# A change to a kernel

A Trainium2 kernel in raw Bass. Each change is traced through the code before it is run; then its result is given, and at the end why.

## The inputs

The reference program's inputs, by name, type and shape:

~~~text
x: float32 [16, 64, 256]
ctx_1024: float32 [16, 256, 256]
L0_xattn_Wq: float32 [256, 256]
L0_xattn_Wk: float32 [256, 256]
L0_xattn_Wv: float32 [256, 256]
L0_xattn_Wo: float32 [256, 256]
L0_xattn_pre_g: float32 [256]
L0_xattn_pre_b: float32 [256]
L0_xattn_ln_g: float32 [256]
L0_xattn_ln_b: float32 [256]
L0_attn_W_qkv: float32 [256, 768]
L0_attn_b_qkv: float32 [768]
L0_attn_W_out: float32 [256, 256]
L0_attn_b_out: float32 [256]
L0_ffn_Wg: float32 [256, 8]
L0_ffn_W1: float32 [8, 256, 1024]
L0_ffn_b1: float32 [8, 1024]
L0_ffn_W2: float32 [8, 1024, 256]
L0_ffn_b2: float32 [8, 256]
~~~

## The kernel

This version passes the check below. Parts that the changes do not touch are left out, as marked.

~~~python
import numpy as np
import concourse.bass as bass
from concourse import mybir
from contextlib import ExitStack
FP32 = mybir.dt.float32
ALU = mybir.AluOpType
ACT = mybir.ActivationFunctionType
AX = mybir.AxisListType
P = 128
B, SQ, D = 16, 64, 256
SK = 256
PAIRS = B // 2
DK = D // P
XH, XD = 8, 32
EPS = 1e-5
CLIP = 10000.0
XSCALE = 1.0 / 16.0
E, FF, CAP = 8, 1024, 256
NT = PAIRS
AH, AD = 16, 16
ASCALE = 0.25
MASKED = -1e30
BF16 = mybir.dt.bfloat16
I32 = mybir.dt.int32
U32 = mybir.dt.uint32
FC = FF // P
SHIFTS = [26, 22, 18, 14, 10, 6, 2, 0]
ROUTE = {name: k + 1 for k, name in enumerate(
    ("lead", "gt_bf", "eq_bf", "eqok", "sel_bf", "slot"))}
SW_ALL = 16 * 6
ACONST = 22
FCONST = 1
def build(nc, t, h_dram, out):
    ctx = ExitStack()
    with ctx:
        def sb(name, shape, dt=FP32):
            return ctx.enter_context(nc.sbuf_tensor(name, shape, dt))
        def sem(name):
            return ctx.enter_context(nc.semaphore(name))
        def at_least(engine, s, value, start=0):
            if not isinstance(value, int) or value > 0:
                engine.wait_ge(s, value + start)
        def alone(engine):
            engine.sem_inc(passed, 1)
        bank = [ctx.enter_context(nc.psum_tensor(f"bank{i}", [P, 512], FP32)) for i in range(8)]
        wq, wk, wv, wo = (sb(n, [P, DK, D]) for n in ("wq", "wk", "wv", "wo"))
        preg, preb = sb("preg", [P, DK]), sb("preb", [P, DK])
        lng, lnb = sb("lng", [P, D]), sb("lnb", [P, D])
        ident = sb("ident", [P, P])
        minus_half = sb("minus_half", [P, 8])
        x = sb("x", [P, PAIRS, D])
        x_base = sb("x_base", [P, PAIRS, D])
        wo_out = sb("wo_out", [P, PAIRS, D])
        x_stats, x_mv = sb("x_stats", [P, PAIRS, 6]), sb("x_mv", [P, PAIRS, 2])
        x_r2 = sb("x_r2", [P, PAIRS])
        x_negmean, x_r, x_v, x_rr = (sb(n, [P, PAIRS]) for n in ("x_negmean", "x_r", "x_v", "x_rr"))
        shared = sb("shared", [P, 8, 1024])
        ctxT = [shared[:, u, :].rearrange("p (c n) -> p c n", c=DK) for u in range(2)]
        ctxN = [shared[:, 2 + u, :].rearrange("p (k n) -> p k n", k=4) for u in range(2)]
# ... lines 60 to 63 left out
        c_veps = sb("c_veps", [P, 4])
        c_rstd = sb("c_rstd", [P, 4])
        zT = shared[:, 6, :].rearrange("p (c n) -> p c n", c=DK)
        zq = sb("zq", [P, D])
        zqT = sb("zqT", [P, DK, P])
        kT = shared[:, 7, :].rearrange("p (c n) -> p c n", c=2)
        bdq = sb("bdq", [P, 2, 4, P])
        v1 = [sb(f"v1_{u}", [P, 4, XH, XD + 1]) for u in range(2)]
        mx, tmx, nmx = sb("mx", [P, XH]), sb("tmx", [P, XH]), sb("nmx", [P, XH])
        nlo, elo = sb("nlo", [P, XH]), sb("elo", [P, XH])
        prob = sb("prob", [P, XH, SK])
        probT = sb("probT", [P, XH, 2, P])
        rsum = sb("rsum", [P, XH, 1])
        o_n = sb("o_n", [P, D])
        o_stats, o_mv = sb("o_stats", [P, 6]), sb("o_mv", [P, 2])
        o_negmean, o_veps, o_rstd = sb("o_negmean", [P, 1]), sb("o_veps", [P, 1]), sb("o_rstd", [P, 1])
        zo, ong, on = sb("zo", [P, D]), sb("ong", [P, D]), sb("on", [P, D])
        onT = sb("onT", [P, DK, P])
        sw = sb("sw", [P, 3, DK, D])
        swo = sb("swo", [P, DK, D])
        bqk = sb("bqk", [P, 2, 2])
        bv, bo = sb("bv", [P, D]), sb("bo", [P, D])
        head_rows = sb("head_rows", [P, 8, SQ])
        causal = sb("causal", [P, 8, SQ], BF16)
        rep_id = sb("rep_id", [P, P], BF16)
        x2, x2b = sb("x2", [P, NT, D]), sb("x2b", [P, NT, D])
        a_stats, a_mv = sb("a_stats", [P, 6]), sb("a_mv", [P, 2])
        a_negmean, a_veps, a_rstd = sb("a_negmean", [P, 1]), sb("a_veps", [P, 1]), sb("a_rstd", [P, 1])
        z1, z1T = sb("z1", [P, D]), sb("z1T", [P, DK, P])
        sqT = sb("sqT", [P, 2, P])
        bdk = sb("bdk", [P, 2, 2, 8, SQ])
        vbd = [sb(f"vbd{u}", [P, 2, 8, 2, AD + 1]) for u in range(2)]
        amx = sb("amx", [P, AH, 1])
        aprob = sb("aprob", [P, AH, SQ])
        aprobT = sb("aprobT", [P, 8, P])
        asum = sb("asum", [P, AH, 1])
        ao, aoT = sb("ao", [P, D]), sb("aoT", [P, DK, P])
        x3 = [sb(f"x3_{u}", [P, D]) for u in range(2)]
        f_stats, f_mv = sb("f_stats", [P, 6]), sb("f_mv", [P, 2])
        f_negmean, f_veps, f_rstd = sb("f_negmean", [P, 1]), sb("f_veps", [P, 1]), sb("f_rstd", [P, 1])
        hh = [sb(f"hh{u}", [P, D]) for u in range(2)]
# ... lines 105 to 129 left out
        token = [sb(f"token{u}", [P, 2]) for u in range(2)]
        g_part = sb("g_part", [P, 2])
        g_slot = [sb(f"g_slot{u}", [P, 2]) for u in range(2)]
        tok = [[sb(f"tok{u}_{q}", [P, 1], U32) for q in range(2)] for u in range(2)]
        tok_out = [[sb(f"tok_out{u}_{q}", [P, 1], U32) for q in range(2)] for u in range(2)]
        ex = [[sb(f"ex{u}_{q}", [P, D]) for q in range(2)] for u in range(2)]
        exT = sb("exT", [P, DK, CAP])
        w1 = [shared[:, 4 * u:4 * u + 2, :].rearrange("p c n -> p (c n)").rearrange("p (c n) -> p c n", c=DK) for u in range(2)]
        w2 = [shared[:, 4 * u + 2:4 * u + 4, :].rearrange("p c n -> p (c n)").rearrange("p (c n) -> p c n", c=FC) for u in range(2)]
        b1 = sb("b1", [P, E, FC])
        b2 = [sb(f"b2_{u}", [P, D]) for u in range(2)]
        hid = sb("hid", [P, FC, CAP])
        yb = sb("yb", [P, 2, D])
        y = [[sb(f"y{u}_{q}", [P, D]) for q in range(2)] for u in range(2)]
        S = [bank[0], bank[1]]
        R = [bank[2], bank[3]]
        PT = [bank[4], bank[5]]
        O = bank[6][:, 0:XH * (XD + 1)].rearrange("p (h e) -> p h e", h=XH)
# ... lines 148 to 171 left out
        aoT_mm, aoT_set, ap_mm, x3_step, fr_set, h_set, hT_mm, hT_set, lg_mm, lg_set = (sem(n) for n in (
            "aoT_mm", "aoT_set", "ap_mm", "x3_step", "fr_set", "h_set", "hT_mm", "hT_set", "lg_mm", "lg_set"))
        x3_out = [sem(f"x3_out{u}") for u in range(2)]
        h_out = [sem(f"h_out{u}") for u in range(2)]
        fconst_set, shift_step = sem("fconst_set"), sem("shift_step")
        b1_in = sem("b1_in")
        w_ffn_in = [sem(f"w_ffn_in{u}") for u in range(2)]
        gate_set, row_mm, wg_set, base_step = sem("gate_set"), sem("row_mm"), sem("wg_set"), sem("base_step")
        search_step, votes_mm = sem("search_step"), sem("votes_mm")
        route_step, lim_mm, tie_mm, slot_mm, info_set = sem("route_step"), sem("lim_mm"), sem("tie_mm"), sem("slot_mm"), sem("info_set")
        hot_set, found_mm, found_step, exT_mm, exT_set = (sem(n) for n in (
            "hot_set", "found_mm", "found_step", "exT_mm", "exT_set"))
        ex_in = [[sem(f"ex_in{u}_{q}") for q in range(2)] for u in range(2)]
        y_out = [sem(f"y_out{q}") for q in range(2)]
        gate_col_set, info_step, zero_set = sem("gate_col_set"), sem("info_step"), sem("zero_set")
        up_mm, hid_set, down_mm, y_step = (sem(n) for n in ("up_mm", "hid_set", "down_mm", "y_step"))
        AO = bank[6][:, 0:AH * (AD + 1)].rearrange("p (h e) -> p h e", h=AH)
        LG = bank[6][:, 3 * P:4 * P]
        X = bank[7]
        passed, half_set = sem("passed"), sem("half_set")
        block = ctx.enter_context(nc.Block())
        def schedule(step, loop, after={}):
            for n in range(2):
                step(n, n % 2, n + 1, True, n > 0, True, False)
                after.get(n, lambda: None)()
            with loop(1, 3) as i:
                step(2 * i, 0, i + 1, True, True, True, True)
                step(2 * i + 1, 1, i + 2, True, True, True, True)
            after.get(NT - 3, lambda: None)()
            for n in range(NT - 2, NT):
                step(n, n % 2, (n + 1) // 2 + 1, n < NT - 1, True, False, True)
                after.get(n, lambda: None)()
        @block.sync
        def _(sp):
# ... lines 206 to 221 left out
            sp.dma_start(x[:, 0:1, :], x_pairs[:, 0:1, :]).then_inc(x0_in, 16)
            sp.dma_start(wv[:, :, :], t["wv"].rearrange("(c p) n -> p c n", p=P)).then_inc(wv_in, 16)
            load_pair(0, 0)
            sp.dma_start(x[:, 1:PAIRS, :], x_pairs[:, 1:PAIRS, :]).then_inc(x_in, 16)
            for w, n in ((wk, "wk"), (wq, "wq"), (wo, "wo")):
                sp.dma_start(w[:, :, :], t[n].rearrange("(c p) n -> p c n", p=P)).then_inc(w_in, 16)
            for w, n in ((preg, "preg"), (preb, "preb")):
                sp.dma_start(w[:, :], t[n]).then_inc(w_in, 16)
            for w, n in ((lng, "lng"), (lnb, "lnb")):
                sp.dma_start(w[:, :], t[n].rearrange("(a n) -> a n", a=1).to_broadcast([P, D])).then_inc(w_in, 16)
            load_pair(1, 1)
            with sp.Fori(0, 3) as i:
# ... lines 234 to 237 left out
            sp.dma_start(wg[:, :, :], t["wg"].rearrange("(c p) n -> p c n", p=P)).then_inc(sw_in, 16)
            sp.dma_start(bqk[:, :, :], t["bqk"]).then_inc(sw_in, 16)
            for w, n in ((bv, "bv"), (bo, "bo")):
                sp.dma_start(w[:, :], t[n].rearrange("(a n) -> a n", a=1).to_broadcast([P, D])).then_inc(sw_in, 16)
            sp.dma_start(b1[:, :, :], t["b1"]).then_inc(b1_in, 16)
            def load_expert(e, u):
                at_least(sp, y_step, 4 * (e - 1))
                alone(sp)
                sp.dma_start(w1[u][:, :, :], t["w1"][bass.ds(e, 1), :, :].rearrange("a (c p) n -> p (a c) n", p=P)).then_inc(w_ffn_in[u], 16)
                sp.dma_start(w2[u][:, :, :], t["w2"][bass.ds(e, 1), :, :].rearrange("a (c p) n -> p (a c) n", p=P)).then_inc(w_ffn_in[u], 16)
                sp.dma_start(b2[u][:, :], t["b2"][bass.ds(e, 1), :].to_broadcast([P, D])).then_inc(w_ffn_in[u], 16)
            sp.wait_ge(pv_mm, NT)
            load_expert(0, 0)
            load_expert(1, 1)
            with sp.Fori(0, NT // 2) as i:
                for u in range(2):
                    n = 2 * i + u
                    sp.wait_ge(x3_step, 4 * n + 1)
                    alone(sp)
                    sp.dma_start(out[bass.ds(n * P, P), :], x3[u][:, :]).then_inc(x3_out[u], 16)
                    sp.wait_ge(h_set, n + 1)
                    alone(sp)
                    sp.dma_start(h_dram[bass.ds(n * P, P), :], hh[u][:, :]).then_inc(h_out[u], 16)
            with sp.Fori(1, 4) as i:
                load_expert(2 * i, 0)
# ... lines 263 to 265 left out
        W_ALL = 16 * 7
        @block.tensor
        def _(pe):
            pe.sem_inc(onT_mm, 1)
            mm, tr = nc.tensor.matmul, nc.tensor.transpose
            def keys_values(m, u, half):
                for k in range(2):
                    kt = 2 * half + k
                    for c in range(DK):
                        last = mm(R[half][:, k * D:(k + 1) * D], ctxT[u][:, c, kt * P:(kt + 1) * P], wv[:, c, :],
                                  start=(c == 0), stop=(c == DK - 1))
                last.then_inc(v_mm, 1)
            def z_transpose(m, u):
                pe.wait_ge(z_set, m + 1)
                for c in range(DK):
                    for k in range(4):
                        last = tr(R[c][:, k * P:(k + 1) * P], zN[u][:, k, c * P:(c + 1) * P], ident[:, :])
                    last.then_inc(zT_mm, 1)
            def zq_transpose(m):
                pe.wait_ge(zq_set, m + 1)
                for c in range(DK):
                    last = tr(X[:, c * P:(c + 1) * P], zq[:, c * P:(c + 1) * P], ident[:, :])
                last.then_inc(zqT_mm, 1)
            def key_project(m, g):
                pe.wait_ge(zTa_set, m + 1)
                pe.wait_ge(zTv_set, m + 1)
                pe.wait_ge(v_set, 2 * m + g + 1)
                for c in range(DK):
                    last = mm(R[g][:, :], wk[:, c, g * P:(g + 1) * P], zT[:, c, :], start=(c == 0), stop=(c == DK - 1))
                last.then_inc(k_mm, 1)
# ... lines 296 to 303 left out
            def out_transpose(n):
                pe.wait_ge(on_set, n + 1)
                for c in range(DK):
                    last = tr(X[:, D + c * P:D + (c + 1) * P], on[:, c * P:(c + 1) * P], ident[:, :])
                last.then_inc(onT_mm, 1)
            def out_project(n, to):
                pe.wait_ge(onT_set, n + 1)
                for c in range(DK):
                    last = mm(to[:, 0:D], onT[:, c, :], wo[:, c, :], start=(c == 0), stop=(c == DK - 1))
                last.then_inc(wo_mm, 1)
# ... lines 314 to 402 left out
            def xattn_last():
                pe.wait_ge(wo_set, NT)
                out_transpose(NT - 1)
                out_project(NT - 1, X)
# ... lines 407 to 416 left out
            def z1_transpose(m):
                pe.wait_ge(z1_set, m + 1)
                at_least(pe, av_set, m)
                for c in range(DK):
                    last = tr(R[0][:, c * P:(c + 1) * P], z1[:, c * P:(c + 1) * P], ident[:, :])
                last.then_inc(z1T_mm, 1)
# ... lines 423 to 430 left out
            def v_project(m):
                for b in range(2):
                    for c in range(DK):
                        for r in range(2):
                            last = mm(R[0][64 * r:64 * r + 64, b * D:(b + 1) * D], z1T[:, c, 64 * b:64 * b + 64],
                                      sw[:, 2, c, :], start=(c == 0), stop=(c == DK - 1))
                last.then_inc(av_mm, 1)
# ... lines 438 to 446 left out
            def ao_project(n):
                pe.wait_ge(aoT_set, n + 1)
                for c in range(DK):
                    last = mm(X[:, 0:D], aoT[:, c, :], swo[:, c, :], start=(c == 0), stop=(c == DK - 1))
                last.then_inc(ap_mm, 1)
            def h_transpose(n, u):
                pe.wait_ge(h_set, n + 1)
                pe.wait_ge(bdk_set, min(n + 3, NT) if isinstance(n, int) else n + 3)
                for c in range(DK):
                    last = tr(R[1][:, c * P:(c + 1) * P], hh[u][:, c * P:(c + 1) * P], ident[:, :])
                last.then_inc(hT_mm, 1)
            def gate_logits(n, norms):
                pe.wait_ge(hT_set, n + 1 + 1)
                at_least(pe, ao_step, 2 * norms)
                at_least(pe, lg_set, n, 1)
                for c in range(DK):
                    last = mm(LG, wg_rep[:, c, :, :], hT[:, c, :], start=(c == 0), stop=(c == DK - 1))
                last.then_inc(lg_mm, 1)
# ... lines 465 to 472 left out
            def prob_transpose_attn(n, g):
                pe.wait_ge(aexp_set, 2 * n + g + 1)
                at_least(pe, apT_set, 2 * n)
                for k in range(4):
                    last = tr(PT[g][:, k * P:(k + 1) * P], aprob[:, 8 * g + 2 * k:8 * g + 2 * k + 2, :], ident[:, :])
                last.then_inc(apT_mm, 1)
# ... lines 479 to 501 left out
            def attn_last():
                ao_transpose(NT - 1)
                h_transpose(NT - 2, 0)
                ao_project(NT - 1)
                gate_logits(NT - 2, NT)
                h_transpose(NT - 1, 1)
                gate_logits(NT - 1, NT)
# ... lines 509 to 521 left out
            pe.wait_ge(route_step, ROUTE["lead"])
            mm(X[:, 0:E], ones_f[:, :], lead[:, :], start=True, stop=True).then_inc(lim_mm, 1)
            def marked(to, marks, start, stop):
                mm(to, upto_bf[:, :], marks[:, :, :], start=start, stop=False)
                for k in range(NT - 1):
                    last = mm(to[:, (k + 1) * E:NT * E], ones_bf[:, :],
                              marks[:, k:k + 1, :].to_broadcast([P, NT - 1 - k, E]), start=False,
                              stop=(stop and k == NT - 2))
                return last
# ... lines 531 to 534 left out
            pe.wait_ge(route_step, ROUTE["eq_bf"])
            marked(R[0][:, 0:NT * E], eq_bf, False, True).then_inc(tie_mm, 1)
            pe.wait_ge(route_step, ROUTE["sel_bf"])
            marked(R[1][:, 0:NT * E], sel_bf, True, True).then_inc(slot_mm, 1)
            def slots(e):
                pe.wait_ge(hot_set, e + 1)
                at_least(pe, found_step, 4 * e - 3)
                for q in range(2):
                    for k in range(NT):
                        last = mm(X[:, 8 * q:8 * q + 5], hot[:, k, q * P:(q + 1) * P],
                                  info[:, bass.ds(e, 1), k, :], start=(k == 0), stop=(k == NT - 1))
                last.then_inc(found_mm, 1)
            def ex_transpose(e, u, turn):
                for q in range(2):
                    pe.wait_ge(ex_in[u][q], 16 * turn)
                    for c in range(DK):
                        last = tr(bank[6][:, c * CAP + q * P:c * CAP + (q + 1) * P], ex[u][q][:, c * P:(c + 1) * P],
                                  ident[:, :])
                last.then_inc(exT_mm, 1)
            def up(e, u, fs):
                for f in fs:
                    if f % 2 == 0:
                        at_least(pe, hid_set, 8 * e - 6 + f)
                    for c in range(DK):
                        last = mm(bank[f // 2][:, (f % 2) * CAP:(f % 2 + 1) * CAP], w1[u][:, c, f * P:(f + 1) * P],
                                  exT[:, c, :], start=(c == 0), stop=(c == DK - 1))
                    if f % 2 == 1:
                        last.then_inc(up_mm, 1)
            def down(e, u, q):
                at_least(pe, y_step, 4 * e - 3 + 2 * q)
                for f in range(FC):
                    if q == 0:
                        pe.wait_ge(hid_set, FC * e + f + 1)
                    last = mm(bank[4 + q][:, 0:D], hid[:, f, q * P:(q + 1) * P], w2[u][:, f, :],
                              start=(f == 0), stop=(f == FC - 1))
                last.then_inc(down_mm, 1)
            def ffn_step(e, u, load, more, post, ahead, second):
                turn = load - u
                pe.wait_ge(exT_set, e + 1)
                pe.wait_ge(w_ffn_in[u], 48 * turn)
                up(e, u, range(0, 2))
                if more:
                    slots(e + 1)
                up(e, u, range(2, 8))
                down(e, u, 0)
                if more:
                    ex_transpose(e + 1, 1 - u, turn + u)
                down(e, u, 1)
# ... lines 583 to 587 left out
        def _(dve):
            dve.sem_inc(lg_set, 1)
            v = nc.vector
            def link(ins, s, value, apart=False):
                ins.then_inc(s, 1)
                dve.wait_ge(s, value)
                if apart:
                    alone(dve)
            def ctx_stats(m, u, load):
                dve.wait_ge(ctxN_in[u], 16 * load)
                at_least(dve, z_set, m)
                for k in range(4):
# ... lines 600 to 606 left out
            def query(m):
                at_least(dve, zqT_mm, m)
                v.tensor_scalar(zq[:, :], x[:, bass.ds(m, 1), :], x_negmean[:, bass.ds(m, 1)], x_rr[:, bass.ds(m, 1)],
                                ALU.add, ALU.mult).then_inc(zq_set, 1)
            def evac_z(m):
                dve.wait_ge(zT_mm, 2 * m + 2)
                v.tensor_scalar(zT[:, 1, :], R[1][:, :], preg[:, 1:2], preb[:, 1:2], ALU.mult, ALU.add).then_inc(zTv_set, 1)
            def evac_q(m):
                dve.wait_ge(q_mm, m + 1)
                for j in range(4):
                    last = v.tensor_copy(bdq[32 * j:32 * j + 32, :, j, :],
                                         X[32 * j:32 * j + 32, 0:D].rearrange("p (g n) -> p g n", g=2))
                last.then_inc(q_set, 1)
            def row_max(n, p):
                dve.wait_ge(s_mm, 4 * n + p + 1)
                h = slice(2 * p, 2 * p + 2)
                link(v.tensor_scalar(prob[:, h, :], S[p % 2][:, :].rearrange("p (j k) -> p j k", j=2),
                                     CLIP / XSCALE, -CLIP / XSCALE, ALU.min, ALU.max), max_step, 12 * n + 3 * p + 1)
                link(v.reduce_max(mx[:, h], prob[:, h, :], AX.X), max_step, 12 * n + 3 * p + 2)
                v.tensor_scalar(nmx[:, h], mx[:, h], -XSCALE, None, ALU.mult).then_inc(max_step, 1)
            def evac_probT(n, p):
                dve.wait_ge(pT_mm, 4 * n + p + 1)
                v.tensor_copy(probT[:, 2 * p:2 * p + 2, :, :],
                              PT[0][:, :].rearrange("p (j k n) -> p j k n", j=2, k=2)).then_inc(pT_setv, 1)
            def evac_onT(n):
                dve.wait_ge(onT_mm, n + 1 + 1)
                v.tensor_copy(onT[:, :, :], X[:, D:2 * D].rearrange("p (c n) -> p c n", c=DK)).then_inc(onT_set, 1)
            def z_out(n):
                dve.wait_ge(ro_set, n + 1)
                v.tensor_scalar(zo[:, :], o_n[:, :], o_negmean[:, :], o_rstd[:, :], ALU.add, ALU.mult).then_inc(zo_set, 1)
# ... lines 637 to 706 left out
            def z_attn(m):
                dve.wait_ge(ar_set, m + 1)
                v.tensor_scalar(z1[:, :], x2[:, bass.ds(m, 1), :], a_negmean[:, :], a_rstd[:, :],
                                ALU.add, ALU.mult).then_inc(z1_set, 1)
            def attn_max(n, g):
                dve.wait_ge(as_mm, 2 * n + g + 1)
                hs = slice(8 * g, 8 * g + 8)
                grid = S[g][:, :].rearrange("p (h k) -> p h k", h=8)
                link(v.reduce_max(amx[:, hs, :], grid, AX.X), amax_step, 4 * n + 2 * g + 1)
                v.tensor_tensor(aprob[:, hs, :], grid, amx[:, hs, :].to_broadcast([P, 8, SQ]),
                                ALU.subtract).then_inc(amax_step, 1)
# ... lines 718 to 736 left out
            def attn_norm(n):
                dve.wait_ge(apv_mm, n + 1)
                link(v.reciprocal(asum[:, :, :], AO[:, :, AD:AD + 1]), ao_step, 2 * n + 1)
                v.tensor_tensor(ao[:, :].rearrange("p (h e) -> p h e", h=AH), AO[:, :, 0:AD],
                                asum[:, :, :].to_broadcast([P, AH, AD]), ALU.mult).then_inc(ao_step, 1)
# ... lines 742 to 752 left out
            def z_ffn(n, u, sent):
                dve.wait_ge(fr_set, n + 1)
                at_least(dve, h_out[u], 16 * sent, 16)
                v.tensor_scalar(hh[u][:, :], x3[u][:, :], f_negmean[:, :], f_rstd[:, :], ALU.add, ALU.mult).then_inc(h_set, 1)
            def keep_logits(n):
                dve.wait_ge(lg_mm, n + 1)
                v.tensor_copy(gate_row[:, bass.ds(n * P, P)], LG).then_inc(lg_set, 1)
# ... lines 760 to 785 left out
            def attn_last():
                z_ffn(NT - 2, 0, 3)
                attn_residual(NT - 1, 1, 3)
                keep_logits(NT - 2)
                z_ffn(NT - 1, 1, 3)
# ... lines 791 to 822 left out
            def route(ins, name):
                link(ins, route_step, ROUTE[name])
# ... lines 825 to 837 left out
            def one_hot(e):
                for k in range(NT):
                    last = v.tensor_scalar(hot[:, k, :], slot_ids[:, :], slot[:, k, bass.ds(e, 1)], None, ALU.is_equal)
                last.then_inc(hot_set, 1)
            def find(e, u):
                dve.wait_ge(found_mm, e + 1)
                link(v.tensor_copy(found[:, :, :], X[:, 0:16].rearrange("p (q c) -> p q c", q=2)[:, :, 0:5]),
                     found_step, 4 * e + 1)
                for q in range(2):
                    last = v.tensor_tensor(tok[u][q][:, :], found[:, q, 0:1], found[:, q, 1:2], ALU.add)
                last.then_inc(found_step, 1)
                v.tensor_tensor(token[u][:, :], found[:, :, 0], found[:, :, 1], ALU.add)
                link(v.tensor_tensor(g_part[:, :], found[:, :, 2], found[:, :, 3], ALU.add), found_step, 4 * e + 3)
                v.tensor_tensor(g_slot[u][:, :], g_part[:, :], found[:, :, 4], ALU.add).then_inc(found_step, 1)
            def evac_exT(e):
                dve.wait_ge(exT_mm, e + 1)
                v.tensor_copy(exT[:, :, :], bank[6][:, :].rearrange("p (c n) -> p c n", c=DK)).then_inc(exT_set, 1)
            def expert_out(e, u, q):
                at_least(dve, y_out[q], 16 * (e - 1))
                if not isinstance(e, int) or e > 1:
                    alone(dve)
                v.tensor_copy(tok_out[u][q][:, :], token[u][:, q:q + 1])
                dve.wait_ge(down_mm, 2 * e + q + 1)
                link(v.tensor_tensor(yb[:, q, :], bank[4 + q][:, 0:D], b2[u][:, :], ALU.add), y_step, 4 * e + 2 * q + 1)
                v.tensor_scalar(y[u][q][:, :], yb[:, q, :], g_slot[u][:, q:q + 1], None, ALU.mult).then_inc(y_step, 1)
            def ffn_step(e, u, load, more, post, ahead, second):
                if more:
                    find(e + 1, 1 - u)
                if ahead:
                    one_hot(e + 2)
                dve.wait_ge(w_ffn_in[u], 48 * (load - u))
                expert_out(e, u, 0)
                if more:
                    evac_exT(e + 1)
                expert_out(e, u, 1)
            one_hot(0)
            dve.wait_ge(info_set, 1)
            find(0, 0)
            one_hot(1)
            evac_exT(0)
            schedule(ffn_step, dve.Fori)
        @block.scalar
        def _(act):
# ... lines 881 to 883 left out
            def exps(n, p):
                act.wait_ge(max_step, 12 * n + 3 * p + 3)
                for j in range(2):
                    h = 2 * p + j
                    last = a.activation(prob[:, h, :], prob[:, h, :], ACT.Exp,
                                        bias=nmx[:, h:h + 1], scale=XSCALE)
                last.then_inc(exp_set, 1)
            def evac_v(m, u, half):
                act.wait_ge(v_mm, 2 * m + half + 1)
                at_least(act, pv_mm, m - 1)
                a.copy(v1[u][:, 2 * half:2 * half + 2, :, 0:XD],
                       R[half][:, :].rearrange("p (k h e) -> p k h e", k=2, h=XH)).then_inc(v_set, 1)
            def evac_k(m, g):
                act.wait_ge(k_mm, 2 * m + g + 1)
                a.copy(kT[:, g, :], R[g][:, :]).then_inc(k_set, 1)
            def evac_z(m):
                act.wait_ge(zT_mm, 2 * m + 1)
                a.activation(zT[:, 0, :], R[0][:, :], ACT.Identity, bias=preb[:, 0:1], scale=preg[:, 0:1]).then_inc(zTa_set, 1)
                act.wait_ge(zqT_mm, m + 1)
                for c in range(DK):
                    last = a.activation(zqT[:, c, :], X[:, c * P:(c + 1) * P], ACT.Identity, bias=preb[:, c:c + 1],
                                        scale=preg[:, c:c + 1])
                last.then_inc(zqT_set, 1)
            def evac_probT(n, p):
                act.wait_ge(pT_mm, 4 * n + p + 1)
                a.copy(probT[:, 2 * p:2 * p + 2, :, :],
                       PT[1][:, :].rearrange("p (j k n) -> p j k n", j=2, k=2)).then_inc(pT_seta, 1)
            def evac_wo(n, bank_):
                act.wait_ge(wo_mm, n + 1)
                a.copy(wo_out[:, bass.ds(n, 1), :], bank_[:, 0:D].rearrange("p (a n) -> p a n", a=1)).then_inc(wo_set, 1)
            def xattn_first():
                evac_v(0, 0, 0)
                evac_v(0, 0, 1)
                act.wait_ge(w_in, W_ALL)
                evac_z(0)
                evac_k(0, 0)
                evac_k(0, 1)
# ... lines 921 to 944 left out
            def gelus(first, last_):
                act.wait_ge(wo_set, last_ + 1)
                for n in range(first, last_):
                    a.activation(wo_out[:, n, :], wo_out[:, n, :], ACT.Gelu).then_inc(gelu_set, 1)
            def evac_z1T(m):
                act.wait_ge(z1T_mm, m + 1)
                a.copy(z1T[:, :, :], R[0][:, 0:D].rearrange("p (c n) -> p c n", c=DK)).then_inc(z1T_set, 1)
            def evac_sq(m):
                act.wait_ge(qk_mm, m + 1)
                for g in range(2):
                    last = a.activation(sqT[:, g, :], R[1][:, g * P:(g + 1) * P], ACT.Identity, bias=bqk[:, 0, g:g + 1])
                last.then_inc(sqT_set, 1)
            def attn_exp(n, g):
                act.wait_ge(amax_step, 4 * n + 2 * g + 2)
                hs = slice(8 * g, 8 * g + 8)
                a.activation(aprob[:, hs, :], aprob[:, hs, :], ACT.Exp, scale=ASCALE).then_inc(aexp_set, 1)
            def evac_aoT(n):
                act.wait_ge(aoT_mm, n + 1)
                a.copy(aoT[:, :, :], X[:, 0:D].rearrange("p (c n) -> p c n", c=DK)).then_inc(aoT_set, 1)
            def evac_hT(n):
                act.wait_ge(hT_mm, n + 1)
                a.copy(hT[:, :, :], R[1][:, 0:D].rearrange("p (c n) -> p c n", c=DK)).then_inc(hT_set, 1)
            def evac_aprobT(n, g):
                act.wait_ge(apT_mm, 2 * n + g + 1)
                a.copy(aprobT[:, 4 * g:4 * g + 4, :], PT[g][:, :].rearrange("p (k n) -> p k n", k=4)).then_inc(apT_set, 1)
            def attn_step(n, u, load, proj, post, ahead, second):
                if second:
                    evac_hT(n - 2)
# ... lines 973 to 982 left out
            def attn_last():
                act.wait_ge(lg_set, NT - 2 + 1)
                a.activation(gate_row[:, 0:(NT - 2) * P], gate_row[:, 0:(NT - 2) * P], ACT.Sigmoid)
                act.sem_inc(passed, 1)
                evac_aoT(NT - 1)
                evac_hT(NT - 2)
                evac_hT(NT - 1)
# ... lines 990 to 994 left out
            upper = gate_row[:, :].bitcast(BF16).rearrange("p (n h) -> p n h", h=2)[:, :, 1]
            act.wait_ge(lg_set, NT - 1 + 1)
            a.activation(gate_row[:, (NT - 2) * P:(NT - 1) * P], gate_row[:, (NT - 2) * P:(NT - 1) * P],
                         ACT.Sigmoid).then_inc(gate_set, 1)
            act.wait_ge(gate_set, 1)
            a.copy(gate_hi[:, 0:(NT - 1) * P], upper[:, 0:(NT - 1) * P])
            act.wait_ge(lg_mm, NT)
            a.activation(gate_row[:, (NT - 1) * P:NT * P], LG, ACT.Sigmoid).then_inc(gate_set, 1)
            act.wait_ge(gate_set, 2)
            a.copy(gate_hi[:, (NT - 1) * P:NT * P], upper[:, (NT - 1) * P:NT * P]).then_inc(gate_set, 1)
            act.wait_ge(b1_in, 16)
            with act.Fori(0, E) as e:
                for f in range(FC):
                    if f % 2 == 0:
                        act.wait_ge(up_mm, 4 * e + f // 2 + 1)
                    a.activation(hid[:, f, :], bank[f // 2][:, (f % 2) * CAP:(f % 2 + 1) * CAP], ACT.Gelu,
                                 bias=b1[:, bass.ds(e, 1), f]).then_inc(hid_set, 1)
        @block.gpsimd
        def _(pool):
            g = nc.gpsimd
            g.memset(minus_half[:, :], -0.5).then_inc(half_set, 1)
            aconst = [0]
            def link(ins, s, value):
                ins.then_inc(s, 1)
                pool.wait_ge(s, value)
            def z_ctx(m, u):
                pool.wait_ge(cstat_set, m + 1)
                link(g.tensor_tensor(c_rstd[:, :], c_veps[:, :], minus_half[:, 0:4], ALU.pow), p_step, m + 1)
                at_least(pool, zT_mm, 2 * m - 2)
# ... lines 1024 to 1028 left out
            def rstd_out(n):
                pool.wait_ge(o_step, 5 * n + 5)
                g.tensor_tensor(o_rstd[:, :], o_veps[:, :], minus_half[:, 0:1], ALU.pow).then_inc(ro_set, 1)
            def norm_out(n):
                pool.wait_ge(zo_set, n + 1)
                at_least(pool, onT_mm, n, 1)
                link(g.tensor_tensor(ong[:, :], zo[:, :], lng[:, :], ALU.mult), on_step, n + 1)
                link(g.tensor_tensor(on[:, :], ong[:, :], lnb[:, :], ALU.add), on_set, n + 1)
                g.tensor_tensor(x_base[:, bass.ds(n, 1), :], x[:, bass.ds(n, 1), :],
                                on[:, :].rearrange("p (a n) -> p a n", a=1), ALU.add).then_inc(xb_set, 1)
            def query_rstd(first, last_, turn):
                pool.wait_ge(x_step, 3 * turn + 3)
                done = 5 * turn
                c = slice(first, last_)
# ... lines 1043 to 1063 left out
                def fill(buf, value):
                    g.memset(buf, value).then_inc(aconst_set, 1)
                    aconst[0] += 1
                    pool.wait_ge(aconst_set, aconst[0])
                def pick(buf, compare, base_, pattern, channel, value):
                    g.affine_select(out=buf, in_=buf, compare_op=compare, fill=value, base=base_, pattern=pattern,
                                    channel_multiplier=channel).then_inc(aconst_set, 1)
                    aconst[0] += 1
                    pool.wait_ge(aconst_set, aconst[0])
# ... lines 1073 to 1110 left out
            def link_pow(dst, src, ready, value, done):
                pool.wait_ge(ready, value)
                g.tensor_tensor(dst[:, :], src[:, :], minus_half[:, 0:1], ALU.pow).then_inc(done, 1)
            def bias_residual(m):
                g.tensor_tensor(x2b[:, bass.ds(m, 1), :], x2[:, bass.ds(m, 1), :],
                                bo[:, :].rearrange("p (a n) -> p a n", a=1), ALU.add).then_inc(x2b_set, 1)
            def attn_step(n, u, load, proj, post, ahead, second):
                if ahead:
                    link_pow(a_rstd, a_veps, a_step, 4 * n + 12, ar_set)
                    bias_residual(n + 2)
                if post:
                    link_pow(f_rstd, f_veps, x3_step, 4 * n, fr_set)
            def attn_last():
                link_pow(f_rstd, f_veps, x3_step, 4 * NT, fr_set)
# ... lines 1125 to 1130 left out
            def part(ins, value):
                link(ins, info_step, value)
            pool.wait_ge(gate_col_set, 1)
            view = info[:, :, :, :].rearrange("p e t c -> p t e c")
            part(g.tensor_copy(view[:, :, :, 2], gate[:, :, :]), 1)
            part(g.tensor_tensor(g_rest[:, :, :], gate[:, :, :], view[:, :, :, 2], ALU.subtract), 2)
            part(g.tensor_copy(view[:, :, :, 3], g_rest[:, :, :]), 3)
            g.tensor_tensor(view[:, :, :, 4], g_rest[:, :, :], view[:, :, :, 3], ALU.subtract).then_inc(info_set, 1)
            def gather(e, u):
                pool.wait_ge(found_step, 4 * e + 2)
                at_least(pool, exT_mm, e - 1)
                alone(pool)
                for q in range(2):
                    g.indirect_dma_start(ex[u][q][:, :], None, h_dram[:, :],
                                         bass.IndirectOffsetOnAxis(ap=tok[u][q][:, :], axis=0)).then_inc(ex_in[u][q], 16)
            def scatter(e, u):
                for q in range(2):
                    at_least(pool, y_out[q], 16 * e)
                for q in range(2):
                    pool.wait_ge(y_step, 4 * e + 2 * q + 2)
                    alone(pool)
                    g.indirect_dma_start(out[:, :], bass.IndirectOffsetOnAxis(ap=tok_out[u][q][:, :], axis=0), y[u][q][:, :],
                                         None, compute_op=ALU.add).then_inc(y_out[q], 16)
            for u in range(2):
                pool.wait_ge(h_out[u], 16 * NT // 2 + 16)
                pool.wait_ge(x3_out[u], 16 * NT // 2 + 16)
            gather(0, 0)
            gather(1, 1)
            scatter(0, 0)
            with pool.Fori(0, 3) as i:
                gather(2 * i + 2, 0)
                scatter(2 * i + 1, 1)
                gather(2 * i + 3, 1)
                scatter(2 * i + 2, 0)
            scatter(7, 1)
def kernel(**inputs):
    import numpy as _np
    import concourse.bacc as _bacc
    from concourse import mybir as _mybir
    from concourse.bass_utils import run_bass_kernel_spmd as _run
    a = {k: _np.asarray(v) for k, v in inputs.items()}
    ctx = a["ctx_1024"].reshape(B * SK, D)
    heads = a["L0_attn_W_qkv"].reshape(D, AH, 3, AD)
    head_b = a["L0_attn_b_qkv"].reshape(AH, 3, AD)
    laid = {
        "x": a["x"].reshape(B * SQ, D), "ctx": ctx, "ctxT": ctx.T,
        "wq": a["L0_xattn_Wq"], "wk": a["L0_xattn_Wk"], "wv": a["L0_xattn_Wv"], "wo": a["L0_xattn_Wo"],
        "preg": a["L0_xattn_pre_g"].reshape(DK, P).T, "preb": a["L0_xattn_pre_b"].reshape(DK, P).T,
        "lng": a["L0_xattn_ln_g"], "lnb": a["L0_xattn_ln_b"],
        "sw": heads.transpose(2, 0, 1, 3).reshape(3, D, D), "swo": a["L0_attn_W_out"],
        "bqk": head_b.transpose(1, 0, 2).reshape(3, 2, P)[:2].transpose(2, 0, 1),
        "bv": head_b[:, 2].reshape(D), "bo": a["L0_attn_b_out"],
        "wg": a["L0_ffn_Wg"], "w1": a["L0_ffn_W1"], "w2": a["L0_ffn_W2"],
        "b1": a["L0_ffn_b1"].reshape(E, FC, P).transpose(2, 0, 1), "b2": a["L0_ffn_b2"],
    }
    nc = _bacc.Bacc("TRN2", target_bir_lowering=False, num_devices=1)
    arrays, t = {}, {}
    for name, arr in laid.items():
        arr = _np.ascontiguousarray(arr)
        arrays[f"in_{name}"] = arr
        t[name] = nc.dram_tensor(f"in_{name}", arr.shape, _mybir.dt.from_np(arr.dtype), kind="ExternalInput").ap()
    h_dram = nc.dram_tensor("h_dram", (B * SQ, D), FP32, kind="Internal").ap()
    out = nc.dram_tensor("out_0", (B * SQ, D), FP32, kind="ExternalOutput").ap()
    build(nc, t, h_dram, out)
    r = _run(nc, [arrays], core_ids=[0])
    return r.results[0]["out_0"].reshape(B, SQ, D)
~~~

## The check

Each version is built for the chip and then run in the instruction-level simulator with its race detector on. The run must end, and the outputs must be finite and agree with the reference within bounds. A version can fail by a data race, a semaphore race, a deadlock, NaN or inf, wrong values, a read of memory that it has not written, or a refusal by the build. The simulator fills memory that was never written with NaN and refuses most reads of bytes that still belong to an earlier tile.

## Change 1, to the kernel above

~~~diff
--- before.py
+++ after.py
@@ -21,6 +21,7 @@
 ASCALE = 0.25
 MASKED = -1e30
 BF16 = mybir.dt.bfloat16
+F32R = mybir.dt.float32r
 I32 = mybir.dt.int32
 U32 = mybir.dt.uint32
 FC = FF // P
@@ -43,14 +44,22 @@
         def alone(engine):
             engine.sem_inc(passed, 1)
         bank = [ctx.enter_context(nc.psum_tensor(f"bank{i}", [P, 512], FP32)) for i in range(8)]
-        wq, wk, wv, wo = (sb(n, [P, DK, D]) for n in ("wq", "wk", "wv", "wo"))
         preg, preb = sb("preg", [P, DK]), sb("preb", [P, DK])
         lng, lnb = sb("lng", [P, D]), sb("lnb", [P, D])
         ident = sb("ident", [P, P])
         minus_half = sb("minus_half", [P, 8])
-        x = sb("x", [P, PAIRS, D])
-        x_base = sb("x_base", [P, PAIRS, D])
-        wo_out = sb("wo_out", [P, PAIRS, D])
+        with ExitStack() as early:
+            def first(name, shape):
+                return early.enter_context(nc.sbuf_tensor(name, shape, FP32))
+            arena = first("arena", [P, 9, 2048])
+            wq, wk, wv, wo = (first(n, [P, DK, D]) for n in ("wq", "wk", "wv", "wo"))
+            bdq = first("bdq", [P, 2, 4, P])
+            v1 = [first(f"v1_{u}", [P, 4, XH, XD + 1]) for u in range(2)]
+        w1_h, w1_l, w2_h, w2_l = ([sb(f"w{k}_{u}", [P, c, 2048 // c], F32R) for u in range(2)]
+                                  for k, c in (("1_h", DK), ("1_l", DK), ("2_h", FC), ("2_l", FC)))
+        hid = sb("hid", [P, FC, CAP])
+        hid_h, hid_l = (sb(n, [P, FC, CAP], F32R) for n in ("hid_h", "hid_l"))
+        x, x_base, wo_out = (arena[:, k, :].rearrange("p (n d) -> p n d", n=PAIRS) for k in range(3))
         x_stats, x_mv = sb("x_stats", [P, PAIRS, 6]), sb("x_mv", [P, PAIRS, 2])
         x_r2 = sb("x_r2", [P, PAIRS])
         x_negmean, x_r, x_v, x_rr = (sb(n, [P, PAIRS]) for n in ("x_negmean", "x_r", "x_v", "x_rr"))
@@ -67,12 +76,10 @@
         zq = sb("zq", [P, D])
         zqT = sb("zqT", [P, DK, P])
         kT = shared[:, 7, :].rearrange("p (c n) -> p c n", c=2)
-        bdq = sb("bdq", [P, 2, 4, P])
-        v1 = [sb(f"v1_{u}", [P, 4, XH, XD + 1]) for u in range(2)]
         mx, tmx, nmx = sb("mx", [P, XH]), sb("tmx", [P, XH]), sb("nmx", [P, XH])
         nlo, elo = sb("nlo", [P, XH]), sb("elo", [P, XH])
-        prob = sb("prob", [P, XH, SK])
-        probT = sb("probT", [P, XH, 2, P])
+        prob = arena[:, 5, :].rearrange("p (h k) -> p h k", h=XH)
+        probT = arena[:, 6, :].rearrange("p (h k n) -> p h k n", h=XH, k=2)
         rsum = sb("rsum", [P, XH, 1])
         o_n = sb("o_n", [P, D])
         o_stats, o_mv = sb("o_stats", [P, 6]), sb("o_mv", [P, 2])
@@ -86,16 +93,16 @@
         head_rows = sb("head_rows", [P, 8, SQ])
         causal = sb("causal", [P, 8, SQ], BF16)
         rep_id = sb("rep_id", [P, P], BF16)
-        x2, x2b = sb("x2", [P, NT, D]), sb("x2b", [P, NT, D])
+        x2, x2b = (arena[:, k, :].rearrange("p (n d) -> p n d", n=NT) for k in (3, 4))
         a_stats, a_mv = sb("a_stats", [P, 6]), sb("a_mv", [P, 2])
         a_negmean, a_veps, a_rstd = sb("a_negmean", [P, 1]), sb("a_veps", [P, 1]), sb("a_rstd", [P, 1])
         z1, z1T = sb("z1", [P, D]), sb("z1T", [P, DK, P])
         sqT = sb("sqT", [P, 2, P])
-        bdk = sb("bdk", [P, 2, 2, 8, SQ])
+        bdk = arena[:, 7, :].rearrange("p (g b h k) -> p g b h k", g=2, b=2, h=8)
         vbd = [sb(f"vbd{u}", [P, 2, 8, 2, AD + 1]) for u in range(2)]
         amx = sb("amx", [P, AH, 1])
-        aprob = sb("aprob", [P, AH, SQ])
-        aprobT = sb("aprobT", [P, 8, P])
+        aprob = arena[:, 8, 0:1024].rearrange("p (h k) -> p h k", h=AH)
+        aprobT = arena[:, 8, 1024:2048].rearrange("p (k n) -> p k n", k=8)
         asum = sb("asum", [P, AH, 1])
         ao, aoT = sb("ao", [P, D]), sb("aoT", [P, DK, P])
         x3 = [sb(f"x3_{u}", [P, D]) for u in range(2)]
@@ -133,12 +140,11 @@
         tok = [[sb(f"tok{u}_{q}", [P, 1], U32) for q in range(2)] for u in range(2)]
         tok_out = [[sb(f"tok_out{u}_{q}", [P, 1], U32) for q in range(2)] for u in range(2)]
         ex = [[sb(f"ex{u}_{q}", [P, D]) for q in range(2)] for u in range(2)]
-        exT = sb("exT", [P, DK, CAP])
+        exT_h, exT_l = (sb(n, [P, DK, CAP], F32R) for n in ("exT_h", "exT_l"))
         w1 = [shared[:, 4 * u:4 * u + 2, :].rearrange("p c n -> p (c n)").rearrange("p (c n) -> p c n", c=DK) for u in range(2)]
         w2 = [shared[:, 4 * u + 2:4 * u + 4, :].rearrange("p c n -> p (c n)").rearrange("p (c n) -> p c n", c=FC) for u in range(2)]
         b1 = sb("b1", [P, E, FC])
         b2 = [sb(f"b2_{u}", [P, D]) for u in range(2)]
-        hid = sb("hid", [P, FC, CAP])
         yb = sb("yb", [P, 2, D])
         y = [[sb(f"y{u}_{q}", [P, D]) for q in range(2)] for u in range(2)]
         S = [bank[0], bank[1]]
@@ -176,6 +182,9 @@
         fconst_set, shift_step = sem("fconst_set"), sem("shift_step")
         b1_in = sem("b1_in")
         w_ffn_in = [sem(f"w_ffn_in{u}") for u in range(2)]
+        b2_in = [sem(f"b2_in{u}") for u in range(2)]
+        w1h_set, w1l_set, w2h_set, w2l_set, hidh_set, hidl_set, exh_set = (sem(n) for n in (
+            "w1h_set", "w1l_set", "w2h_set", "w2l_set", "hidh_set", "hidl_set", "exh_set"))
         gate_set, row_mm, wg_set, base_step = sem("gate_set"), sem("row_mm"), sem("wg_set"), sem("base_step")
         search_step, votes_mm = sem("search_step"), sem("votes_mm")
         route_step, lim_mm, tie_mm, slot_mm, info_set = sem("route_step"), sem("lim_mm"), sem("tie_mm"), sem("slot_mm"), sem("info_set")
@@ -241,11 +250,15 @@
                 sp.dma_start(w[:, :], t[n].rearrange("(a n) -> a n", a=1).to_broadcast([P, D])).then_inc(sw_in, 16)
             sp.dma_start(b1[:, :, :], t["b1"]).then_inc(b1_in, 16)
             def load_expert(e, u):
+                at_least(sp, w1l_set, e - 1)
+                alone(sp)
+                sp.dma_start(w1[u][:, :, :], t["w1"][bass.ds(e, 1), :, :].rearrange("a (c p) n -> p (a c) n", p=P)).then_inc(w_ffn_in[u], 16)
+                at_least(sp, w2l_set, e - 1)
+                alone(sp)
+                sp.dma_start(w2[u][:, :, :], t["w2"][bass.ds(e, 1), :, :].rearrange("a (c p) n -> p (a c) n", p=P)).then_inc(w_ffn_in[u], 16)
                 at_least(sp, y_step, 4 * (e - 1))
                 alone(sp)
-                sp.dma_start(w1[u][:, :, :], t["w1"][bass.ds(e, 1), :, :].rearrange("a (c p) n -> p (a c) n", p=P)).then_inc(w_ffn_in[u], 16)
-                sp.dma_start(w2[u][:, :, :], t["w2"][bass.ds(e, 1), :, :].rearrange("a (c p) n -> p (a c) n", p=P)).then_inc(w_ffn_in[u], 16)
-                sp.dma_start(b2[u][:, :], t["b2"][bass.ds(e, 1), :].to_broadcast([P, D])).then_inc(w_ffn_in[u], 16)
+                sp.dma_start(b2[u][:, :], t["b2"][bass.ds(e, 1), :].to_broadcast([P, D])).then_inc(b2_in[u], 16)
             sp.wait_ge(pv_mm, NT)
             load_expert(0, 0)
             load_expert(1, 1)
@@ -555,23 +568,30 @@
                 for f in fs:
                     if f % 2 == 0:
                         at_least(pe, hid_set, 8 * e - 6 + f)
+                    to = bank[f // 2][:, (f % 2) * CAP:(f % 2 + 1) * CAP]
+                    cols = slice(f * P, (f + 1) * P)
                     for c in range(DK):
-                        last = mm(bank[f // 2][:, (f % 2) * CAP:(f % 2 + 1) * CAP], w1[u][:, c, f * P:(f + 1) * P],
-                                  exT[:, c, :], start=(c == 0), stop=(c == DK - 1))
+                        mm(to, w1_h[u][:, c, cols], exT_h[:, c, :], start=(c == 0), stop=False)
+                        mm(to, w1_h[u][:, c, cols], exT_l[:, c, :], start=False, stop=False)
+                        last = mm(to, w1_l[u][:, c, cols], exT_h[:, c, :], start=False, stop=(c == DK - 1))
                     if f % 2 == 1:
                         last.then_inc(up_mm, 1)
             def down(e, u, q):
                 at_least(pe, y_step, 4 * e - 3 + 2 * q)
+                pe.wait_ge(w2l_set, e + 1)
+                to = bank[4 + q][:, 0:D]
+                cols = slice(q * P, (q + 1) * P)
                 for f in range(FC):
-                    if q == 0:
-                        pe.wait_ge(hid_set, FC * e + f + 1)
-                    last = mm(bank[4 + q][:, 0:D], hid[:, f, q * P:(q + 1) * P], w2[u][:, f, :],
-                              start=(f == 0), stop=(f == FC - 1))
+                    if q == 0 and f % 2 == 0:
+                        pe.wait_ge(hidl_set, FC // 2 * e + f // 2 + 1)
+                    mm(to, hid_h[:, f, cols], w2_h[u][:, f, :], start=(f == 0), stop=False)
+                    mm(to, hid_h[:, f, cols], w2_l[u][:, f, :], start=False, stop=False)
+                    last = mm(to, hid_l[:, f, cols], w2_h[u][:, f, :], start=False, stop=(f == FC - 1))
                 last.then_inc(down_mm, 1)
             def ffn_step(e, u, load, more, post, ahead, second):
                 turn = load - u
                 pe.wait_ge(exT_set, e + 1)
-                pe.wait_ge(w_ffn_in[u], 48 * turn)
+                pe.wait_ge(w1l_set, e + 1)
                 up(e, u, range(0, 2))
                 if more:
                     slots(e + 1)
@@ -851,7 +871,21 @@
                 v.tensor_tensor(g_slot[u][:, :], g_part[:, :], found[:, :, 4], ALU.add).then_inc(found_step, 1)
             def evac_exT(e):
                 dve.wait_ge(exT_mm, e + 1)
-                v.tensor_copy(exT[:, :, :], bank[6][:, :].rearrange("p (c n) -> p c n", c=DK)).then_inc(exT_set, 1)
+                rows = bank[6][:, :].rearrange("p (c n) -> p c n", c=DK)
+                link(v.tensor_copy(exT_h[:, :, :], rows), exh_set, e + 1)
+                v.tensor_tensor(exT_l[:, :, :], rows, exT_h[:, :, :].bitcast(FP32), ALU.subtract).then_inc(exT_set, 1)
+            def hid_low(e, pairs):
+                for k in pairs:
+                    dve.wait_ge(hidh_set, FC // 2 * e + k + 1)
+                    fs = slice(2 * k, 2 * k + 2)
+                    v.tensor_tensor(hid_l[:, fs, :], hid[:, fs, :], hid_h[:, fs, :].bitcast(FP32),
+                                    ALU.subtract).then_inc(hidl_set, 1)
+            def w1_high(e, u, turn):
+                dve.wait_ge(w_ffn_in[u], 32 * turn)
+                v.tensor_copy(w1_h[u][:, :, :], w1[u][:, :, :]).then_inc(w1h_set, 1)
+            def w2_low(e, u):
+                dve.wait_ge(w2h_set, e + 1)
+                v.tensor_tensor(w2_l[u][:, :, :], w2[u][:, :, :], w2_h[u][:, :, :].bitcast(FP32), ALU.subtract).then_inc(w2l_set, 1)
             def expert_out(e, u, q):
                 at_least(dve, y_out[q], 16 * (e - 1))
                 if not isinstance(e, int) or e > 1:
@@ -862,14 +896,20 @@
                 v.tensor_scalar(y[u][q][:, :], yb[:, q, :], g_slot[u][:, q:q + 1], None, ALU.mult).then_inc(y_step, 1)
             def ffn_step(e, u, load, more, post, ahead, second):
                 if more:
+                    w1_high(e + 1, 1 - u, load)
+                hid_low(e, (0, 1))
+                if more:
                     find(e + 1, 1 - u)
                 if ahead:
                     one_hot(e + 2)
-                dve.wait_ge(w_ffn_in[u], 48 * (load - u))
+                hid_low(e, (2, 3))
+                dve.wait_ge(b2_in[u], 16 * (load - u))
                 expert_out(e, u, 0)
                 if more:
                     evac_exT(e + 1)
                 expert_out(e, u, 1)
+                if more:
+                    w2_low(e + 1, 1 - u)
             one_hot(0)
             dve.wait_ge(info_set, 1)
             find(0, 0)
@@ -1002,13 +1042,26 @@
             a.activation(gate_row[:, (NT - 1) * P:NT * P], LG, ACT.Sigmoid).then_inc(gate_set, 1)
             act.wait_ge(gate_set, 2)
             a.copy(gate_hi[:, (NT - 1) * P:NT * P], upper[:, (NT - 1) * P:NT * P]).then_inc(gate_set, 1)
+            act.wait_ge(x3_step, 4 * NT)
+            act.wait_ge(w_ffn_in[0], 32)
+            a.copy(w1_h[0][:, :, :], w1[0][:, :, :]).then_inc(w1h_set, 1)
+            a.copy(w2_h[0][:, :, :], w2[0][:, :, :]).then_inc(w2h_set, 1)
             act.wait_ge(b1_in, 16)
-            with act.Fori(0, E) as e:
+            def ffn_step(e, u, load, more, post, ahead, second):
                 for f in range(FC):
                     if f % 2 == 0:
                         act.wait_ge(up_mm, 4 * e + f // 2 + 1)
-                    a.activation(hid[:, f, :], bank[f // 2][:, (f % 2) * CAP:(f % 2 + 1) * CAP], ACT.Gelu,
-                                 bias=b1[:, bass.ds(e, 1), f]).then_inc(hid_set, 1)
+                    features = bank[f // 2][:, (f % 2) * CAP:(f % 2 + 1) * CAP]
+                    bias = b1[:, bass.ds(e, 1), f]
+                    a.activation(hid[:, f, :], features, ACT.Gelu, bias=bias)
+                    last = a.activation(hid_h[:, f, :], features, ACT.Gelu, bias=bias)
+                    last.then_inc(hid_set, 1)
+                    if f % 2 == 1:
+                        act.sem_inc(hidh_set, 1)
+                if more:
+                    act.wait_ge(w_ffn_in[1 - u], 32 * load)
+                    a.copy(w2_h[1 - u][:, :, :], w2[1 - u][:, :, :]).then_inc(w2h_set, 1)
+            schedule(ffn_step, act.Fori)
         @block.gpsimd
         def _(pool):
             g = nc.gpsimd
@@ -1151,18 +1204,27 @@
                     alone(pool)
                     g.indirect_dma_start(out[:, :], bass.IndirectOffsetOnAxis(ap=tok_out[u][q][:, :], axis=0), y[u][q][:, :],
                                          None, compute_op=ALU.add).then_inc(y_out[q], 16)
+            def w1_low(e, u, quarters):
+                pool.wait_ge(w1h_set, e + 1)
+                for k in quarters:
+                    cols = slice(k * FF // 4, (k + 1) * FF // 4)
+                    last = g.tensor_tensor(w1_l[u][:, :, cols], w1[u][:, :, cols], w1_h[u][:, :, cols].bitcast(FP32),
+                                           ALU.subtract)
+                return last
+            w1_low(0, 0, range(4)).then_inc(w1l_set, 1)
+            pool.wait_ge(w2h_set, 1)
+            g.tensor_tensor(w2_l[0][:, :, :], w2[0][:, :, :], w2_h[0][:, :, :].bitcast(FP32), ALU.subtract).then_inc(w2l_set, 1)
             for u in range(2):
                 pool.wait_ge(h_out[u], 16 * NT // 2 + 16)
                 pool.wait_ge(x3_out[u], 16 * NT // 2 + 16)
             gather(0, 0)
-            gather(1, 1)
-            scatter(0, 0)
-            with pool.Fori(0, 3) as i:
-                gather(2 * i + 2, 0)
-                scatter(2 * i + 1, 1)
-                gather(2 * i + 3, 1)
-                scatter(2 * i + 2, 0)
-            scatter(7, 1)
+            def ffn_step(e, u, load, more, post, ahead, second):
+                if more:
+                    w1_low(e + 1, 1 - u, (0, 1))
+                    gather(e + 1, 1 - u)
+                    w1_low(e + 1, 1 - u, (2, 3)).then_inc(w1l_set, 1)
+                scatter(e, u)
+            schedule(ffn_step, pool.Fori)
 def kernel(**inputs):
     import numpy as _np
     import concourse.bacc as _bacc
~~~

### Trace

**1. The hunks, in order.**
- `F32R` is added.
- An `early` ExitStack holds `arena`, `wq..wo`, `bdq` and `v1`. After it closes, `w1_h`, `w1_l`, `w2_h`, `w2_l`, `hid`, `hid_h` and `hid_l` are allocated. `x`, `x_base` and `wo_out` become arena rows 0 to 2.
- The old `bdq` and `v1` are removed; `prob` and `probT` are rows 5 and 6.
- `x2` and `x2b` are rows 3 and 4, `bdk` row 7, `aprob` and `aprobT` row 8.
- `exT` becomes `exT_h` and `exT_l`; the old `hid` moves.
- Semaphores `b2_in`, `w1h_set`, `w1l_set`, `w2h_set`, `w2l_set`, `hidh_set`, `hidl_set` and `exh_set` are added.
- SP: `load_expert` gates each of its three loads separately.
- PE: `up` and `down` use three products per chunk (banks 0-3, and 4 and 5); waits change.
- DVE: `evac_exT` splits, and `hid_low`, `w1_high` and `w2_low` are added.
- ACT: it makes the first high copies, computes Gelu twice, and uses `schedule`.
- Pool: `w1_low`, the first `w2_l`, and a rescheduled gather and scatter.

**2. Expert weight loads.** Does splitting `w_ffn_in` from 48 to 32 leave a wait short? Each expert adds 16 for `w1` and 16 for `w2`. For expert 1, `w1_high(1, 1, load=1)` waits 32. For expert 2 at e=1, `load` is 1+1=2 under `step(n, n % 2, n + 1...)`, but `w_ffn_in[0]` needs 64 for its second load; 32*2 is 64. At e=2 (i=1) `load`=2, and expert 3 in slot 1 needs 64. At e=6, `load`=4, and expert 7 needs 128. The next `w1` load waits on `w1l_set` for the expert two before, whose `w1h_set` follows a complete 32. The counts agree.

**3. `b2_in`.** At e=0 the wait is 16*(1-0)=16; at e=1 16*(2-1)=16; at e=6 16*4=64; at e=7 `load`=5 and u=1 gives 64. Four loads per slot give 64. This closes.

**4. `hid` pair counters.** `hidh_set` gains one after odd f, so four per expert; `hid_low` asks 4e+k+1. `hidl_set` gains four per expert and `down` asks 4e+f//2+1. `hid_set` remains eight per expert. The numbers agree, but what raises `hidh_set`? The line is `act.sem_inc(hidh_set, 1)`, with no wait on `hid_set` before it. The Trainium skill (PSUM, engine versus sequencer instructions) states that an increment on a sequencer-only instruction can fire while the preceding engine instruction is still in flight. ACT's activation then may still write `hid_h[:, f]` when DVE passes `dve.wait_ge(hidh_set, ...)` and reads both `hid` and `hid_h`. The attached increment goes to `hid_set`, which DVE does not await here. This is a possible read-after-write race, in the last phase of the kernel.

**5. Operands.** The F32R writes are copies, activations and subtractions into SBUF; `bitcast(FP32)` is used on reads. Pool touches only SBUF. `evac_exT` reads one PSUM tensor per instruction. `up` and `down` open each group once with `start`, and each group finishes before another half of that bank begins. Nothing illegal is seen here.

**6. New tensors over the arena.** Bytes per partition, counted from the base after `minus_half`:
- `arena`: 9*2048*4 = 73728, so 0 to 73728.
- `wq..wo`: 4*2048, to 81920.
- `bdq`: 2*4*128*4 = 4096, to 86016.
- `v1_0`: 4*8*33*4 = 4224, to 90240. `v1_1`: to 94464.

On exit from `early` this space is returned. The later allocations restart there: eight weight tensors at 8192 give 65536, `hid` takes it to 73728, and `hid_h` and `hid_l` to 90112. `w1_h[0]` lies on `x`, `w1_h[1]` on `x_base`, `w1_l` on `wo_out` and `x2`, `w2_h` on `x2b` and `prob`, `w2_l` on `probT` and `bdk`, `hid` on `aprob`, and `hid_h` on the projection weights. The first ACT write waits `x3_step` 4*NT = 32, which comes after the last attention residual; Pool's first writes follow `w1h_set` and `w2h_set`. Those reuses are late and ordered.

**7. What comes after 90112?** The released region ends at 94464, so 4352 bytes remain. Who gets them? The next allocations are printed without a gap: `x_stats` 8*6*4 = 192 (90112 to 90304), `x_mv` 64 (to 90368), `x_r2` 32 (to 90400), four of 32 (to 90528), then `shared` of 32768 from 90528. Row 0 of `shared` is 90528 to 94624, and it is `ctxT[0]`.
So `x_stats` covers the tail of `v1_0` and the head of `v1_1`; `x_mv` and the small statistics lie in `v1_1`; and `ctxT[0]` shares 3936 bytes with `v1_1`. All of these names are live together in cross-attention, unlike the FFN tensors.

**8. First meeting of the overlap.** In `v1_0`, block k=3, head 7 starts at 86016+3168+924 = 90108. Element e=1 is at 90112, the first byte of `x_stats`. `evac_v(0, 0, 1)` writes k=2..3, all heads, e=0..31, so it writes over `x_stats` for pair 0 and later pairs. Its waits are `v_mm` at 2 and `at_least(act, pv_mm, m - 1)`, which is nothing at m=0. The DVE statistics use `x_stats` from the `x0_in` load, whose own lines (`query_stats`) are left out. `keys_values` as printed needs `ctxT` and `wv`, no statistic. No printed wait orders the ACT write with those accesses.

**9. Middle trip.** At m=1, `evac_v(1, 1, half)` writes `v1[1]`, which shares 3936 bytes with `ctxT[0]`. `load_pair(2, 0)` refills that slot for pair 2, and its guard is left out. PE needs `ctxT[0]` intact for pair 2 and `v1[1]` intact for pair 1's values at overlapping times. Even fully ordered, prefetching pair 2 before the values of pair 1 would mix the bytes. The later waits `pv_mm` and `v_mm` were placed for separate buffers, and the diff adds none in cross-attention.

**10. Other places.** Pool's `schedule` gives gather 1, scatter 0, gather 2, scatter 1 and so on; `gather(e+1)` waits `found_step` 4e+6, supplied by `find(e+1)` before DVE's waits on output. `w2_low(e+1)` follows `expert_out(e, u, 1)`, and PE needs it only in `down(e+1)`. No cycle appears. The alias of step 7 is met far earlier than step 4.

**11. Weighing.** The main fault is that the `early` region is 4352 bytes larger than the tensors meant to reuse it, so `x_stats`, its neighbours and `ctxT[0]` land on live `v1`. Its first sign should be unordered accesses by ACT, DVE or a load to the same SBUF bytes, which the race detector reports. Wrong values are the alternative if hidden waits order the first accesses. The possible `hidh_set` race comes second. The forecast is a data race.

Verdict before the run: it fails with a data race (chance of passing: 6 in 100).

### Result

The version read memory that it had not written, or went out of bounds.

~~~text
RuntimeError: Attempt to read data for sbuf tensor x_stats (id: 31) accessed memory that's potentially conflicting with
  - v1_0 (line 53, 
~~~

## Trying a fix

Step 7 found it: the cut message names x_stats (90112 to 90304), on v1_0 (86016 to 90240). Late-only tensors must fill the missing 4352 bytes: exT_h, exT_l and yb give 6144 without copying live data. Step 4's detached hidh_set increment is mended too.

~~~diff
--- before.py
+++ after.py
@@ -60,4 +60,6 @@
         hid = sb("hid", [P, FC, CAP])
         hid_h, hid_l = (sb(n, [P, FC, CAP], F32R) for n in ("hid_h", "hid_l"))
+        exT_h, exT_l = (sb(n, [P, DK, CAP], F32R) for n in ("exT_h", "exT_l"))
+        yb = sb("yb", [P, 2, D])
         x, x_base, wo_out = (arena[:, k, :].rearrange("p (n d) -> p n d", n=PAIRS) for k in range(3))
         x_stats, x_mv = sb("x_stats", [P, PAIRS, 6]), sb("x_mv", [P, PAIRS, 2])
@@ -141,10 +143,8 @@
         tok_out = [[sb(f"tok_out{u}_{q}", [P, 1], U32) for q in range(2)] for u in range(2)]
         ex = [[sb(f"ex{u}_{q}", [P, D]) for q in range(2)] for u in range(2)]
-        exT_h, exT_l = (sb(n, [P, DK, CAP], F32R) for n in ("exT_h", "exT_l"))
         w1 = [shared[:, 4 * u:4 * u + 2, :].rearrange("p c n -> p (c n)").rearrange("p (c n) -> p c n", c=DK) for u in range(2)]
         w2 = [shared[:, 4 * u + 2:4 * u + 4, :].rearrange("p c n -> p (c n)").rearrange("p (c n) -> p c n", c=FC) for u in range(2)]
         b1 = sb("b1", [P, E, FC])
         b2 = [sb(f"b2_{u}", [P, D]) for u in range(2)]
-        yb = sb("yb", [P, 2, D])
         y = [[sb(f"y{u}_{q}", [P, D]) for q in range(2)] for u in range(2)]
         S = [bank[0], bank[1]]
@@ -184,6 +184,6 @@
         w_ffn_in = [sem(f"w_ffn_in{u}") for u in range(2)]
         b2_in = [sem(f"b2_in{u}") for u in range(2)]
-        w1h_set, w1l_set, w2h_set, w2l_set, hidh_set, hidl_set, exh_set = (sem(n) for n in (
-            "w1h_set", "w1l_set", "w2h_set", "w2l_set", "hidh_set", "hidl_set", "exh_set"))
+        w1h_set, w1l_set, w2h_set, w2l_set, hidl_set, exh_set = (sem(n) for n in (
+            "w1h_set", "w1l_set", "w2h_set", "w2l_set", "hidl_set", "exh_set"))
         gate_set, row_mm, wg_set, base_step = sem("gate_set"), sem("row_mm"), sem("wg_set"), sem("base_step")
         search_step, votes_mm = sem("search_step"), sem("votes_mm")
@@ -877,5 +877,5 @@
             def hid_low(e, pairs):
                 for k in pairs:
-                    dve.wait_ge(hidh_set, FC // 2 * e + k + 1)
+                    dve.wait_ge(hid_set, FC * e + 2 * k + 2)
                     fs = slice(2 * k, 2 * k + 2)
                     v.tensor_tensor(hid_l[:, fs, :], hid[:, fs, :], hid_h[:, fs, :].bitcast(FP32),
@@ -1057,6 +1057,4 @@
                     last = a.activation(hid_h[:, f, :], features, ACT.Gelu, bias=bias)
                     last.then_inc(hid_set, 1)
-                    if f % 2 == 1:
-                        act.sem_inc(hidh_set, 1)
                 if more:
                     act.wait_ge(w_ffn_in[1 - u], 32 * load)
~~~

With exT_h, exT_l and yb ahead of x_stats, allocation resumes at 96256, past the early end at 94464. Their first writes follow exT_mm or down_mm, long after v1 is last read, and the space total stays the same. DVE now waits for 8e + 2k + 2 on hid_set, raised by the second activation of each odd f. Left-out lines may still order an arena reuse badly, but the printed waits look complete. Chance of passing: 83 in 100.

The patched version passed the check.

The run confirms that the new layout and the `hid_set` wait pass together; neither was tested alone, and the patched version was not run on a chip. The patch cures the overlap and keeps every FFN product. DVE's wait moves to `hid_set`, whose increment is attached to the second activation of each `f`; the count it asks for is reached at the odd `f` of the pair. "must fill" is too strong: giving `v1` bytes outside `early` would also end the region below 90112.

## Why change 1 failed

The deciding rule is the check's own: most reads of bytes that still belong to an earlier tile are refused. Before the change `v1` and `x_stats` came from separate live allocations, so no bytes were shared and no wait was needed.

A chip would likely be harmed too (not run). `x_negmean` and `x_rr` lie in `v1_1`, where `evac_v(1, 1, 0)` writes and `query` reads later columns, likely filled earlier, by lines that are left out.

The trace in hindsight. Steps 7 and 8 reached the cause, and their numbers recount correctly. Step 11 chose the wrong class with "which the race detector reports". It assumed that the first objection to aliased live tensors would be unordered access. The printed check says that the simulator "refuses most reads of bytes that still belong to an earlier tile", which fits two named tensors in use together on shared bytes, whether or not the accesses are ordered. Step 8 tested only for a missing wait and never held the overlap against that sentence.

Step 9 kept to `ctxT[0]` and did not follow `x_negmean` and `x_rr`, which `query` prints as read. Step 6 does not say what `hid_l` lies over: `bdq` and most of `v1_0`, a late reuse.

The second fault, in step 4, stands by the code and the Trainium skill's PSUM page: `act.sem_inc(hidh_set, 1)` is not a completion signal. The patched version does not have it, since `hid_low` waits for `hid_set`, whose increment is attached to the activation. No run shows that fault.

To carry over. When a scope's SBUF is freed for reuse, add up both sides: any tensor allocated past the last intended reuser but inside the freed span shares bytes with the scope's tensors. Where those are still in use when the new tensor is, forecast an ownership refusal by this simulator, before looking for missing waits.
